# A change to a kernel

A Trainium2 kernel in Tile for eight cores. Each change is traced through the code before it is run; then its result is given, and at the end why.

## The inputs

From the reference program:

~~~python
kernel_name = 'mk_adaln_d1_jaxref_r8_888ff4'
~~~

The reference program's inputs, by name, type and shape, before any split over the cores:

~~~text
L0_attn_x: bfloat16 [1, 2048, 256]
L0_attn_rms_w: bfloat16 [256]
L0_attn_wq: bfloat16 [256, 256]
L0_attn_wk: bfloat16 [256, 64]
L0_attn_wv: bfloat16 [256, 64]
L0_attn_wo: bfloat16 [256, 256]
L0_ffn_gate_weight: bfloat16 [16, 256]
L0_ffn_e_score_correction_bias: bfloat16 [16]
L0_ffn_gate_w: bfloat16 [16, 128, 256]
L0_ffn_up_w: bfloat16 [16, 128, 256]
L0_ffn_down_w: bfloat16 [16, 256, 128]
L0_ffn_sh_gate_w: bfloat16 [256, 256]
L0_ffn_sh_up_w: bfloat16 [256, 256]
L0_ffn_sh_down_w: bfloat16 [256, 256]
L0_c: bfloat16 [1, 256]
L0_wmod: bfloat16 [256, 1536]
~~~

## The kernel

This version passes the check below.

~~~python
import ml_dtypes
import numpy as np
import concourse.bass as bass
from concourse import mybir
A = mybir.AluOpType
F = mybir.ActivationFunctionType
X = mybir.AxisListType.X
BF = mybir.dt.bfloat16
F32 = mybir.dt.float32
HF = mybir.dt.float16
AX8 = ("core_a", "core_b", "hbm")
NEG = -1e30
CFG = {'acp': ['V', 'V'], 'x2c': ['V', 'V'], 'dg': ['V', 'V'], 'h': ['V', 'V'], 'r2': ['A', 'P'], 'wdir': [(0, 3), (1, 1), (1, 3)], 'wpool': [(0, 3), (1, 5)]}
ORDER = """
max:0 xid:0 red:0:2 xid:1 vaug red:0:3 red:0:1 score:0 gate red:0:0 sub:0:2 natdg sub:0:1 exp:0:2 spin:21
spin:10 spin:14 exp:0:1 sub:0:3 spin:22 sub:0:0 exp:0:3 max:1 exp:0:0 gab red:1:2 spin:17 pack gbc red:1:3
spin:18 pv:0:1 packc red:1:0 pv:0:0 woG pv:0:2 pv:0:3 red:1:1 score:1 recip:0 at:0 sub:1:3 trigB sub:1:2
exp:1:3 atr:0 sub:1:1 acp:0 exp:1:2 sub:1:0 waitA aout:0 shw exp:1:1 spin:0 pv:1:2 bn:0 spin:1 exp:1:0 aggr:0
pv:1:1 x2c:0 pv:1:3 r2:0 dsh pv:1:0 spin:6 recip:1 table dg:0 spin:5 at:1 z2:0 h2:0:0 atr:1 spin:23 acp:1
h2:0:1 aout:1 waitB gu:0:3 bn:1 gu:0:2 aggr:1 silu:0:3 vadd:1 x2c:1 r2:1 logits:0 gu:0:4 silu:0:2 act:0:3
tanh:0 uc:0:2 gu:0:7 dg:1 rsc:0 R:0:0 silu:0:4 R:0:1 act:0:2 R:0:2 z2:1 R:0:3 uc:0:4 gu:0:8 R:0:4 h2:1:0
silu:0:7 act:0:4 R:0:5 gu:0:6 h2:1:1 silu:0:8 R:0:6 act:0:7 gu:0:1 silu:0:6 act:0:8 logits:1 uc:0:6 gu:1:1
R:0:7 silu:0:1 R:0:8 act:0:6 tanh:1 R:0:9 gu:1:5 uc:0:1 R:1:0 R:0:10 silu:1:1 R:1:1 rsc:1 R:1:2 gu:1:4 R:0:11
R:1:3 act:0:1 silu:1:5 R:1:4 act:1:1 gu:1:7 act:1:5 silu:1:4 R:1:5 R:0:12 gu:1:8 uc:1:4 R:1:6 R:0:13 silu:1:7
R:1:7 act:1:4 wtr:0 R:1:8 gu:1:0 uc:1:7 wcp:0 R:1:9 silu:1:8 act:1:7 R:1:10 gu:1:2 silu:1:0 act:1:8 gu:1:3
R:1:11 act:1:0 silu:1:2 R:1:12 gu:1:6 uc:1:2 R:1:13 silu:1:3 act:1:2 wb:1:0 silu:1:6 act:1:3 wb:1:3 wbc:1:0
wb:1:1 wei:1:7 down:1:0 uc:1:6 wei:1:3 wb:1:2 down:1:7 act:1:6 wei:1:1 wbc:1:2 wei:1:2 down:1:3 wei:1:8
down:1:1 down:1:2 wei:1:4 wei:1:5 down:1:8 wei:1:6 down:1:4 down:1:6 down:1:5 gu:0:5 fin:1 wei:0:8 wei:0:3
flush gu:0:0 wei:0:6 silu:0:5 wei:0:1 wei:0:4 down:0:8 silu:0:0 wei:0:7 down:0:1 act:0:5 down:0:6 act:0:0
down:0:7 down:0:3 wei:0:5 wei:0:2 down:0:0 down:0:5 down:0:2 down:0:4 fin:0
"""
def input_shard_spec():
    return {
        "L0_ffn_gate_w": (AX8, None, None),
        "L0_ffn_up_w": (AX8, None, None),
        "L0_ffn_down_w": (AX8, None, None),
        "L0_ffn_sh_gate_w": (AX8, None),
        "L0_ffn_sh_up_w": (AX8, None),
        "L0_ffn_sh_down_w": (AX8, None),
    }
def _tables():
    d = np.arange(16)
    inv = 1.0 / 10000.0 ** (np.arange(0, 16, 2) / 16.0)
    sgn = np.where(d % 2 == 0, -1.0, 1.0)
    rope = np.zeros((8, 128, 896), np.float32)
    mask = np.zeros((8, 128, 288 + 512), np.float32)
    i = np.arange(32)[:, None]
    for c in range(8):
        pos = 256 * c - 64 + np.arange(320)
        ang = np.maximum(pos, 0)[None, :] * inv[d // 2][:, None]
        cos, sin = np.cos(ang), np.sin(ang) * sgn[:, None]
        q = np.concatenate([0.25 * cos[:, 64:], -0.25 * sin[:, 64:]], 0)
        rope[c, :, 0:256] = np.tile(q, (4, 1))
        rope[c, :, 256:576] = np.tile(cos, (8, 1))
        rope[c, :, 576:896] = np.tile(np.concatenate([sin, -sin], 0), (4, 1))
        jj = np.arange(96)[None, :]
        for v in range(3):
            ok = (jj >= i) & (jj <= i + 64)
            if c == 0 and v < 2:
                ok = ok & (jj >= 64 - 32 * v)
            mask[c, :, 96 * v : 96 * v + 96] = np.tile(np.where(ok, 0.0, NEG), (4, 1))
        j = np.arange(128)[None, :]
        for v in range(2):
            for t in range(2):
                qi = 32 * t + i
                ok = (j >= qi) & (j <= qi + 64)
                if c == 0 and v == 0:
                    ok = ok & (j >= 64)
                o = 288 + (v * 2 + t) * 128
                mask[c, :, o : o + 128] = np.tile(np.where(ok, 0.0, NEG), (4, 1))
    ident = np.eye(128, dtype=np.float32)
    onehot = np.tile(np.eye(32, dtype=np.float32), (4, 4))
    const = np.concatenate([ident, onehot], 1)
    b = ml_dtypes.bfloat16
    return rope.astype(np.float16), mask.astype(b), const.astype(b)
def kernel(tc, ins, outs):
    nc = tc.nc
    S, V, G, T, SP = nc.scalar, nc.vector, nc.gpsimd, nc.tensor, nc.sync
    x_d = ins["L0_attn_x"][0]
    out = outs[0]
    rope_np, mask_np, const_np = _tables()
    rope_d = nc.inline_tensor(rope_np, name="rope_t")
    mask_d = nc.inline_tensor(mask_np, name="mask_t")
    const_d = nc.inline_tensor(const_np, name="const_t")
    with (
        tc.sbuf_pool(name="sb", bufs=1) as sb,
        tc.sbuf_pool(name="wk", bufs=3) as wk,
        tc.psum_pool(name="ps", bufs=8) as ps,
        tc.tile_pool(name="dr", bufs=1, space=bass.MemoryType.DRAM) as dr,
    ):
        def bank(name, dt=F32):
            return ps.tile([128, 512 if dt == F32 else 1024], dt, name=name, tag="bk")
        def sbt(shape, dt, name):
            return sb.tile(shape, dt, name=name)
        warm = sbt([128, 512], BF, "warm")
        G.memset(warm[:], 0.0)
        epsln = sbt([128, 2], F32, "epsln")
        G.memset(epsln[:, 0:1], 1e-5)
        G.memset(epsln[:, 1:2], 1e-6)
        mhalf = sbt([128, 1], F32, "mhalf")
        G.memset(mhalf[:], -0.5)
        onesm = sbt([128, 128], BF, "onesm")
        G.memset(onesm[:], 1.0 / 256.0)
        xh = sbt([128, 256], BF, "xh")
        G.memset(xh[64:128, :], 0.0)
        gs8 = sbt([128, 2, 8], F32, "gs8")
        G.memset(gs8[:], NEG)
        vaug = sbt([128, 4, 4, 17], HF, "vaug")
        G.memset(vaug[:], 1.0)
        S.preload_act_table_set("natural_log_exp_and_others")
        pid = SP.partition_id()
        xt = sbt([128, 2, 256], BF, "xt")
        const = sbt([128, 256], BF, "const")
        crt = sbt([128, 2], BF, "crt")
        rmt = sbt([128, 2], BF, "rmt")
        gwn = sbt([32, 128], BF, "gwn")
        wmod = sbt([128, 2, 1536], BF, "wmod")
        wm_d = ins["L0_wmod"].rearrange("(c p) n -> p c n", p=128)
        natg = sbt([128, 2, 256], BF, "natg")
        natu = sbt([128, 2, 256], BF, "natu")
        natd = sbt([128, 2, 2, 128], BF, "natd")
        nats = sbt([96, 256], BF, "nats")
        wq = sbt([128, 2, 256], BF, "wq")
        wkb = sbt([128, 2, 64], BF, "wkb")
        wvb = sbt([128, 2, 64], BF, "wvb")
        wo = sbt([128, 2, 256], BF, "wo")
        rope = sbt([128, 896], HF, "rope")
        mask = sbt([128, 800], BF, "mask")
        biasb = sbt([128, 16], BF, "biasb")
        S.dma_start(out=wmod[:, :, 0:512], in_=wm_d[:, :, 0:512])
        S.dma_start(out=crt[:], in_=ins["L0_c"].rearrange("o (c p) -> p (o c)", p=128))
        S.dma_start(out=const[:], in_=const_d[:])
        SP.dma_start(out=xt[:], in_=x_d[bass.ds(pid * 256, 256), :].rearrange("(t p) f -> p t f", p=128))
        SP.dma_start(out=xh[0:64, :], in_=x_d[bass.ds(((pid + 7) % 8) * 256 + 192, 64), :])
        SP.dma_start(out=rmt[:], in_=ins["L0_attn_rms_w"].rearrange("(c p) -> p c", p=128))
        SP.dma_start(out=wkb[:], in_=ins["L0_attn_wk"].rearrange("(c p) n -> p c n", p=128))
        SP.dma_start(out=wq[:], in_=ins["L0_attn_wq"].rearrange("(c p) n -> p c n", p=128))
        SP.dma_start(out=rope[:], in_=rope_d[bass.ds(pid, 1)].rearrange("o p w -> (o p) w"))
        SP.dma_start(out=wvb[:], in_=ins["L0_attn_wv"].rearrange("(c p) n -> p c n", p=128))
        SP.dma_start(out=natg[:], in_=ins["L0_ffn_gate_w"].rearrange("n f h -> f n h"))
        SP.dma_start(out=natu[:], in_=ins["L0_ffn_up_w"].rearrange("n f h -> f n h"))
        SP.dma_start(out=wmod[:, :, 512:1536], in_=wm_d[:, :, 512:1536])
        SP.dma_start(out=mask[:], in_=mask_d[bass.ds(pid, 1)].rearrange("o p w -> (o p) w"))
        SP.dma_start(out=nats[0:32, :], in_=ins["L0_ffn_sh_gate_w"][:])
        SP.dma_start(out=nats[32:64, :], in_=ins["L0_ffn_sh_up_w"][:])
        SP.dma_start(out=nats[64:96, :], in_=ins["L0_ffn_sh_down_w"][:])
        SP.dma_start(out=natd[:], in_=ins["L0_ffn_down_w"].rearrange("n (c p) f -> p n c f", p=128))
        SP.dma_start(out=wo[:], in_=ins["L0_attn_wo"].rearrange("(c p) n -> p c n", p=128))
        SP.dma_start(out=gwn[:], in_=ins["L0_ffn_gate_weight"].rearrange("n (c p) -> (n c) p", p=128))
        SP.dma_start(
            out=biasb[:], in_=ins["L0_ffn_e_score_correction_bias"][:].partition_broadcast(128)
        )
        ident = const[:, 0:128]
        idh = sbt([128, 128], HF, "idh")
        onehot = const[:, 128:256]
        wpkA = sbt([128, 1216], BF, "wpkA")
        wpkB = sbt([128, 512], BF, "wpkB")
        wallA = sbt([128, 8, 1216], BF, "wallA")
        wallB = sbt([128, 8, 512], BF, "wallB")
        fin = [sbt([128, 256], BF, f"fin{t}") for t in range(2)]
        every = [sbt([128, 8, 256], BF, f"every{t}") for t in range(2)]
        with tc.collective(
            replica_groups=[list(range(8))],
            shared_outs=[wallA[:], wallB[:], every[0][:], every[1][:]],
            sems=4,
        ) as cc, tc.manual_schedule(
            engines={mybir.EngineType.PE, mybir.EngineType.Activation, mybir.EngineType.DVE, mybir.EngineType.Pool}
        ):
            wps = bank("wps")
            def spin(k, n=256):
                for _ in range(k):
                    T.matmul(wps[:, 0:n], lhsT=warm[:, 0:128], rhs=warm[:, 0:n], start=True, stop=True)
            spin(11)
            ec = sbt([128, 2], F32, "ec")
            cs = sbt([128, 2], HF, "cs")
            S.activation(out=ec[:], in_=crt[:], func=F.Exp, scale=-1.0)
            S.activation(out=ec[:], in_=ec[:], func=F.Ln, bias=1.0)
            S.activation(out=ec[:], in_=ec[:], func=F.Exp, scale=-1.0)
            for c in range(2):
                S.mul(cs[:, c : c + 1], crt[:, c : c + 1], ec[:, c : c + 1])
            modp = bank("modp")
            for k, j in enumerate((0, 1, 2, 3)):
                for c in range(2):
                    T.matmul(modp[:, k : k + 1], lhsT=wmod[:, c, j * 128 : j * 128 + 128], rhs=cs[:, c : c + 1], start=c == 0, stop=c == 1)
            spin(6)
            st = sbt([128, 3, 6], F32, "st")
            mv = sbt([128, 3, 2], F32, "mv")
            for k, src in enumerate((xt[:, 0, :], xt[:, 1, :], xh[:])):
                V.bn_stats(out=st[:, k, :], in_=src)
            for k in range(3):
                V.bn_aggr(out=mv[:, k, :], in_=st[:, k, :])
            rstd = sbt([128, 3], F32, "rstd")
            S.activation(out=rstd[:], in_=mv[:, :, 1], func=F.Ln, bias=epsln[:, 0:1])
            S.activation(out=rstd[:], in_=rstd[:], func=F.Exp, scale=-0.5)
            xc = sbt([128, 3, 256], HF, "xc")
            dg = sbt([128, 3, 128], HF, "dg")
            for k, src in enumerate((xt[:, 0, :], xt[:, 1, :], xh[:])):
                V.tensor_scalar(out=xc[:, k, :], in0=src, scalar1=mv[:, k, 0:1], scalar2=None, op0=A.subtract)
            for k in range(3):
                V.tensor_scalar(out=dg[:, k, :], in0=ident, scalar1=rstd[:, k : k + 1], scalar2=None, op0=A.mult)
            moda = sbt([128, 2, 2], F32, "moda")
            modr = sbt([128, 2, 2], F32, "modr")
            V.tensor_copy(out=moda[:, 0, :], in_=modp[:, 0:2])
            V.tensor_scalar(out=moda[:, 1, :], in0=modp[:, 2:4], scalar1=1.0, scalar2=None, op0=A.add)
            V.tensor_tensor(out=modr[:], in0=moda[:], in1=rmt[:].unsqueeze(1).broadcast_to([128, 2, 2]), op=A.mult)
            wqA = sbt([128, 4, 2, 4, 2, 16], HF, "wqA")
            wkA = sbt([128, 2, 2, 4, 2, 16], HF, "wkA")
            wks = wkb[:].rearrange("p c (g d) -> p (c g) d", g=4)
            wkd = wkA[:].rearrange("p a c g u d -> p a u (c g) d")
            for a in range(2):
                G.tensor_copy(out=wkd[:, a, a], in_=wks)
                for e in range(2):
                    G.tensor_copy(out=wkd[:, a, 1 - a, :, e::2], in_=wks[:, :, 1 - e :: 2])
            wqs = wq[:].rearrange("p c (g r d) -> p r (c g) d", g=4, r=4)
            wqd = wqA[:].rearrange("p r c g s d -> p s r (c g) d")
            G.tensor_copy(out=wqd[:, 0], in_=wqs)
            G.tensor_copy(out=idh[:], in_=ident)
            biasp = sbt([128, 16], F32, "biasp")
            G.tensor_scalar(out=biasp[:], in0=biasb[:], scalar1=0.5, scalar2=None, op0=A.add)
            zT = [bank(f"zT{c}") for c in range(2)]
            zS = [bank(f"zS{c}") for c in range(2)]
            for z, c in ((zT, 1), (zS, 0), (zT, 0), (zS, 1)):
                if True:
                    cc_ = slice(c * 128, c * 128 + 128)
                    T.matmul(z[c][:, 64:192], lhsT=xc[:, 0, cc_], rhs=dg[:, 0, :], start=True, stop=True)
                    T.matmul(z[c][:, 192:320], lhsT=xc[:, 1, cc_], rhs=dg[:, 1, :], start=True, stop=True)
                    T.matmul(z[c][:, 0:64], lhsT=xc[0:64, 2, cc_], rhs=dg[0:64, 2, 0:64], start=True, stop=True)
            hT = sbt([128, 2, 320], HF, "hT")
            sq = sbt([128, 2, 320], BF, "sq")
            for c in range(2):
                S.activation(out=sq[:, c, :], in_=zS[c][:, 0:320], func=F.Square, scale=moda[:, 1, c : c + 1], bias=moda[:, 0, c : c + 1])
                V.tensor_scalar(out=hT[:, 1 - c, :], in0=zT[1 - c][:, 0:320], scalar1=modr[:, 1, 1 - c : 2 - c], scalar2=modr[:, 0, 1 - c : 2 - c], op0=A.mult, op1=A.add)
            V.tensor_copy(out=wqd[:, 1], in_=wqs)
            kps = [bank("kA"), bank("kB")]
            qps = [bank("q0"), bank("q1")]
            msp = bank("msp")
            def kmm(s, c):
                T.matmul(kps[s][:, 0:320], lhsT=wkA[:, s, c].rearrange("p g u d -> p (g u d)"), rhs=hT[:, c, :], start=c == 1, stop=c == 0)
            def qmm(r):
                for c in range(2):
                    T.matmul(qps[r // 2][:, (r % 2) * 256 : (r % 2) * 256 + 256], lhsT=wqA[:, r, c].rearrange("p g s d -> p (g s d)"), rhs=hT[:, c, 64:320], start=c == 0, stop=c == 1)
            kmm(0, 1)
            kmm(1, 1)
            pw0 = bank("pw0", BF)
            for n in range(2):
                for c in range(2):
                    T.transpose(pw0[:, (n * 2 + c) * 128 : (n * 2 + c + 1) * 128], natg[:, n, c * 128 : c * 128 + 128], ident)
            kmm(0, 0)
            kmm(1, 0)
            for c in range(2):
                T.matmul(msp[:, 0:320], lhsT=onesm[:], rhs=sq[:, c, :], start=c == 0, stop=c == 1)
            for n in range(2):
                for c in range(2):
                    o = 512 + (n * 2 + c) * 128
                    T.transpose(pw0[:, o : o + 128], natu[:, n, c * 128 : c * 128 + 128], ident)
            qmm(2)
            qmm(3)
            qmm(0)
            qmm(1)
            modq = bank("modq")
            for k in range(8):
                for c in range(2):
                    T.matmul(modq[:, k : k + 1], lhsT=wmod[:, c, (4 + k) * 128 : (5 + k) * 128], rhs=cs[:, c : c + 1], start=c == 0, stop=c == 1)
            vps = bank("vp")
            for b in range(4):
                for c in range(2):
                    T.matmul(vps[:, 256 + b : 257 + b], lhsT=sq[:, c, 64 * b : 64 * b + 128], rhs=onesm[:, 0:1], start=c == 0, stop=c == 1)
            for b in range(4):
                for c in range(2):
                    T.matmul(vps[:, b * 64 : b * 64 + 64], lhsT=hT[:, c, 64 * b : 64 * b + 128], rhs=wvb[:, c, :], start=c == 0, stop=c == 1)
            lnms = sbt([128, 320], F32, "lnms")
            rs2 = sbt([128, 320], HF, "rs2")
            S.activation(out=lnms[:], in_=msp[:, 0:320], func=F.Ln, bias=epsln[:, 1:2])
            S.activation(out=rs2[:], in_=lnms[:], func=F.Exp, scale=-0.5)
            q1s = sbt([128, 512], HF, "q1s")
            S.copy(out=q1s[:], in_=qps[1][:])
            modb = sbt([128, 8], F32, "modb")
            S.copy(out=modb[:], in_=modq[:, 0:8])
            S.copy(out=wpkA[:, 0:1024], in_=pw0[:, 0:1024])
            rs2c = sbt([128, 4], F32, "rs2c")
            S.activation(out=rs2c[:], in_=vps[:, 256:260], func=F.Ln, bias=epsln[:, 1:2])
            S.activation(out=rs2c[:], in_=rs2c[:], func=F.Exp, scale=-0.5)
            k1 = sbt([128, 320], HF, "k1")
            k2 = sbt([128, 320], HF, "k2")
            khat = sbt([128, 320], HF, "khat")
            V.tensor_tensor(out=k1[:], in0=kps[0][:, 0:320], in1=rope[:, 256:576], op=A.mult)
            V.tensor_tensor(out=k2[:], in0=kps[1][:, 0:320], in1=rope[:, 576:896], op=A.mult)
            V.tensor_tensor(out=k1[:], in0=k1[:], in1=k2[:], op=A.add)
            qtab = sbt([128, 256], HF, "qtab")
            V.tensor_tensor(out=qtab[:], in0=rope[:, 0:256], in1=rs2[:, 64:320], op=A.mult)
            V.tensor_tensor(out=khat[:], in0=k1[:], in1=rs2[:], op=A.mult)
            qhat = sbt([128, 8, 4, 32], HF, "qhat")
            def op_qh(t):
                cs_ = slice(4 * t, 4 * t + 4)
                for h, srcq in ((0, qps[0]), (1, q1s)):
                    V.tensor_tensor(
                        out=qhat[:, cs_, 2 * h : 2 * h + 2, :].rearrange("p c r q -> p r c q"),
                        in0=srcq[:].rearrange("p (r c q) -> p r c q", r=2, c=8)[:, :, cs_],
                        in1=qtab[:].rearrange("p (c q) -> p c q", c=8)[:, cs_].unsqueeze(1).broadcast_to([128, 2, 4, 32]),
                        op=A.mult,
                    )
            def op_vaug():
                V.tensor_tensor(
                    out=vaug[:, :, :, 0:16], in0=vps[:, 0:256].rearrange("p (b g d) -> p b g d", b=4, g=4),
                    in1=rs2c[:].unsqueeze(2).unsqueeze(3).broadcast_to([128, 4, 4, 16]), op=A.mult,
                )
            op_qh(0)
            op_qh(1)
            modc = modb[:].rearrange("p (a b) -> p a b", a=4)[:, 0::3]
            cbp = sbt([128, 2], F32, "cbp")
            gs = sbt([128, 2, 2], F32, "gs")
            gm = sbt([128, 2, 2], F32, "gm")
            gcol = sbt([128, 2, 2], F32, "gcol")
            gch = sbt([128, 2, 2], HF, "gch")
            G.tensor_scalar(out=cbp[:], in0=modb[:, 4:6], scalar1=1.0, scalar2=None, op0=A.add)
            G.tensor_scalar(out=gs[:], in0=modc, scalar1=0.0, scalar2=0.5, op0=A.is_ge, op1=A.subtract)
            G.tensor_scalar(out=gm[:], in0=modc, scalar1=-1.0, scalar2=0.25, op0=A.mult, op1=A.max)
            def op_gate():
                V.tensor_tensor(out=gm[:], in0=gm[:], in1=modc, op=A.max)
                V.scalar_tensor_tensor(out=gcol[:], in0=gm[:], scalar=2.0, in1=gs[:], op0=A.mult, op1=A.mult)
                G.tensor_copy(out=gch[:], in_=gcol[:])
            natdg = sbt([128, 2, 2, 128], BF, "natdg")
            def op_natdg():
              for c in range(2):
                G.tensor_scalar(out=natdg[:, :, c, :], in0=natd[:, :, c, :], scalar1=gcol[:, 1, c : c + 1], scalar2=None, op0=A.mult)
            pws = bank("pws", BF)
            for c in range(2):
                T.transpose(pws[:, c * 96 : c * 96 + 96], nats[0:96, c * 128 : c * 128 + 128], const[0:96, 0:96])
            T.transpose(pws[:, 256:288], gwn[:], const[0:32, 0:32])
            S.copy(out=wpkA[:, 1024:1216], in_=pws[:, 0:192])
            gwT = sbt([128, 2, 16], BF, "gwT")
            S.copy(out=gwT[:], in_=pws[:, 256:288].rearrange("p (n c) -> p c n", c=2))
            wincA = cc.remote_dma_broadcast_einops(wallA[:], wpkA[:], remote_sem=cc.sems[0], repeat="R p f -> S p R f")
            gabS = sbt([128, 512], HF, "gabS")
            gbc = gabS[:, 256:512]
            woG = sbt([128, 2, 256], HF, "woG")
            wincB = []
            B_ = {}
            def op_gab():
                B_["gab"] = gab = bank("gab")
                for k in range(4):
                    T.matmul(gab[:, k * 128 : k * 128 + 128], lhsT=gch[:, k // 2, k % 2 : k % 2 + 1].broadcast_to([128, 128]), rhs=idh[:], start=True, stop=True)
            def op_woG():
                G.tensor_tensor(out=woG[:], in0=wo[:], in1=gabS[:, 0:256].unsqueeze(1).broadcast_to([128, 2, 256]), op=A.mult)
            def op_gbc():
                S.copy(out=gabS[:], in_=B_["gab"][:])
            def op_pack():
                B_["pw1"] = pw1 = bank("pw1", BF)
                for n in range(2):
                    for c in range(2):
                        o = (n * 2 + c) * 128
                        T.transpose(pw1[:, o : o + 128], natdg[:, n, c, :], ident)
            def op_packc():
                S.copy(out=wpkB[:], in_=B_["pw1"][:, 0:512])
            def op_trigB():
                wincB.append(cc.remote_dma_broadcast_einops(wallB[:], wpkB[:], remote_sem=cc.sems[3], repeat="R p f -> S p R f"))
            def op_waitA():
                cc.wait_inc(cc.sems[0], wincA, acquire=[wallA[:]])
            def op_waitB():
                cc.wait_inc(cc.sems[3], wincB[0], acquire=[wallB[:]])
            def op_table():
                S.preload_act_table_set("silu_and_others")
            negm = sbt([128, 8, 4], BF, "negm")
            mb = {}
            def op_max(t):
                gg = range(4)
                mb.update({(t, g): bank(f"mx{t}{g}") for g in gg})
                for ci in range(4):
                    c32 = 4 * t + ci
                    v = min(c32, 2)
                    for g in gg:
                        rows = slice(32 * g, 32 * g + 32)
                        T.matmul(
                            mb[t, g][:, ci * 96 : ci * 96 + 96],
                            lhsT=qhat[rows, c32].rearrange("p r q -> p (r q)"),
                            rhs=khat[rows, 32 * c32 : 32 * c32 + 96],
                            start=ci == 0, stop=False, skip_group_check=True, tile_position=(32 * g, 0),
                        )
                    for g in gg:
                        rows = slice(32 * g, 32 * g + 32)
                        T.matmul(
                            mb[t, g][:, ci * 96 : ci * 96 + 96],
                            lhsT=onehot[rows, :], rhs=mask[rows, 96 * v : 96 * v + 96],
                            start=False, stop=True, skip_group_check=True, tile_position=(32 * g, 0),
                        )
            def op_red(t, g):
                V.tensor_reduce(out=negm[:, 4 * t : 4 * t + 4, g], in_=mb[t, g][:, 0:384].rearrange("p (c k) -> p c k", c=4), axis=X, op=A.max, negate=True)
            sp = {}
            def op_score(t):
                gg = range(4)
                for g in gg:
                    sp[t, g] = bank(f"sc{t}{g}")
                for cj in range(2):
                    c64 = 2 * t + cj
                    for g in gg:
                        rows = slice(32 * g, 32 * g + 32)
                        T.matmul(
                            sp[t, g][:, cj * 256 : cj * 256 + 256],
                            lhsT=khat[rows, 64 * c64 : 64 * c64 + 128],
                            rhs=qhat[rows, 2 * c64 : 2 * c64 + 2].rearrange("p u r q -> p r u q"),
                            start=cj == 0, stop=False, skip_group_check=True, tile_position=(32 * g, 0),
                        )
                    for u in range(2):
                        o = 288 + (min(c64, 1) * 2 + u) * 128
                        for g in gg:
                            rows = slice(32 * g, 32 * g + 32)
                            T.matmul(
                                sp[t, g][:, cj * 256 : cj * 256 + 256].rearrange("p (r u q) -> p u r q", u=2, q=32)[:, u],
                                lhsT=mask[rows, o : o + 128], rhs=onehot[rows, :],
                                start=False, stop=False, skip_group_check=True, tile_position=(32 * g, 0),
                            )
            pts = {}
            def op_sub(t, g):
                for cj in range(2):
                    for u in range(2):
                        c32 = 4 * t + 2 * cj + u
                        T.matmul(
                            sp[t, g][:, cj * 256 : cj * 256 + 256].rearrange("p (r u q) -> p u r q", u=2, q=32)[:, u],
                            lhsT=negm[:, c32, g : g + 1].broadcast_to([128, 128]), rhs=ident,
                            start=False, stop=True, skip_group_check=True,
                        )
            def op_exp(t, g):
                pts[t, g] = wk.tile([128, 2, 4, 64], HF, name=f"pt{g}", bufs=2)
                S.activation(out=pts[t, g][:].rearrange("p c r q -> p (c r q)"), in_=sp[t, g][:], func=F.Exp)
            x2 = {}
            pvb = {}
            def op_pv(t, g):
                if t not in pvb:
                    pvb[t] = bank(f"pv{t}")
                for r in range(4):
                    for cj in range(2):
                        T.matmul(
                            pvb[t][64 * cj : 64 * cj + 64, (g * 4 + r) * 17 : (g * 4 + r) * 17 + 17],
                            lhsT=pts[t, g][:, cj, r, :], rhs=vaug[:, 2 * t + cj, g, :],
                            start=True, stop=True, skip_group_check=True, tile_position=(0, 64 * cj),
                        )
            def two(shape, dt, name):
                return [sbt(shape, dt, f"{name}{t}") for t in range(2)]
            rden, at, aT = two([128, 16], F32, "rden"), two([128, 16, 16], HF, "at"), two([128, 2, 128], HF, "aT")
            st2, mv2, r2 = two([128, 6], F32, "st2"), two([128, 2], F32, "mv2"), two([128, 1], F32, "r2")
            nmu, x2c, dg2 = two([128, 1], F32, "nmu"), two([128, 256], HF, "x2c"), two([128, 128], HF, "dg2")
            h2T = two([128, 2, 128], HF, "h2T")
            def op_recip(t):
                V.reciprocal(out=rden[t][:], in_=pvb[t][:, 0:272].rearrange("p (h d) -> p h d", d=17)[:, :, 16])
            def op_at(t):
                pvv = pvb[t][:, 0:272].rearrange("p (h d) -> p h d", d=17)
                V.tensor_tensor(out=at[t][:], in0=pvv[:, :, 0:16], in1=rden[t][:].unsqueeze(2).broadcast_to([128, 16, 16]), op=A.mult)
            def op_atr(t):
                B_["atp", t] = atp = bank(f"atp{t}", HF)
                atf = at[t][:].rearrange("p h d -> p (h d)")
                for c in range(2):
                    T.transpose(atp[:, c * 128 : c * 128 + 128], atf[:, c * 128 : c * 128 + 128], idh[:])
            def op_acp(t):
                dst, src = aT[t][:].rearrange("p c q -> p (c q)"), B_["atp", t][:, 0:256]
                if CFG["acp"][t] == "A":
                    S.copy(out=dst, in_=src)
                else:
                    V.tensor_copy(out=dst, in_=src)
            def op_xid(t):
                x2[t] = bank(f"x2_{t}")
                if t == 1:
                    T.matmul(x2[t][:, 256:512], lhsT=warm[:, 0:128], rhs=warm[:, 0:256], start=True, stop=False, skip_group_check=True)
                T.matmul(x2[t][:, 0:256], lhsT=ident, rhs=xt[:, t, :], start=True, stop=False, skip_group_check=True)
            def op_spin(k):
                T.matmul(x2[1][:, 256:512], lhsT=warm[:, 0:128], rhs=warm[:, 0:256], start=False, stop=True, skip_group_check=True)
            def op_aout(t):
                for c in range(2):
                    T.matmul(x2[t][:, 0:256], lhsT=aT[t][:, c, :], rhs=woG[:, c, :], start=False, stop=c == 1, skip_group_check=True)
            def op_bn(t):
                V.bn_stats(out=st2[t][:], in_=x2[t][:, 0:256])
            def op_aggr(t):
                V.bn_aggr(out=mv2[t][:], in_=st2[t][:])
            def op_vadd(t):
                V.tensor_scalar(out=r2[t][:], in0=mv2[t][:, 1:2], scalar1=1e-5, scalar2=None, op0=A.add)
            def op_r2(t):
                if CFG["r2"][t] == "P":
                    G.tensor_tensor(out=r2[t][:], in0=r2[t][:], in1=mhalf[:], op=A.pow)
                else:
                    S.activation(out=r2[t][:], in_=mv2[t][:, 1:2], func=F.Ln, bias=epsln[:, 0:1])
                    S.activation(out=r2[t][:], in_=r2[t][:], func=F.Exp, scale=-0.5)
            def op_nm(t):
                V.tensor_scalar(out=nmu[t][:], in0=mv2[t][:, 0:1], scalar1=-1.0, scalar2=None, op0=A.mult)
            def op_x2c(t):
                if CFG["x2c"][t] == "A":
                    S.activation(out=x2c[t][:], in_=x2[t][:, 0:256], func=F.Identity, bias=nmu[t][:])
                else:
                    V.tensor_scalar(out=x2c[t][:], in0=x2[t][:, 0:256], scalar1=mv2[t][:, 0:1], scalar2=None, op0=A.subtract)
            def op_dg(t):
                if CFG["dg"][t] == "A":
                    S.mul(dg2[t][:], ident, r2[t][:])
                else:
                    V.tensor_scalar(out=dg2[t][:], in0=ident, scalar1=r2[t][:], scalar2=None, op0=A.mult)
            z2p = {}
            def op_z2(t):
                split = CFG["h"][t] == "A"
                z0 = bank(f"z2p{t}")
                z2p[t, 0] = z0[:, 0:128]
                z2p[t, 1] = bank(f"z2q{t}")[:, 0:128] if split else z0[:, 128:256]
                for c in range(2):
                    T.matmul(z2p[t, c], lhsT=x2c[t][:, c * 128 : c * 128 + 128], rhs=dg2[t][:], start=True, stop=True)
            def op_h2(t, c):
                if c == 1 and CFG["h"][t] == "A":
                    S.activation(out=h2T[t][:, c, :], in_=z2p[t, c], func=F.Identity, scale=cbp[:, c : c + 1], bias=modb[:, 2 + c : 3 + c])
                else:
                    V.tensor_scalar(out=h2T[t][:, c, :], in0=z2p[t, c], scalar1=cbp[:, c : c + 1], scalar2=modb[:, 2 + c : 3 + c], op0=A.mult, op1=A.add)
            wbs = sbt([128, 2, 16, 128], BF, "wbs")
            lgp = {}
            def op_logits(t):
                lgp[t] = bank(f"lgp{t}")
                for c in range(2):
                    T.matmul(lgp[t][:, 0:16], lhsT=h2T[t][:, c, :], rhs=gwT[:, c, :], start=c == 0, stop=c == 1)
            rops, wgts = {}, {}
            def op_rsc(t):
                G.tensor_scalar(out=rops[t][0][:], in0=rops[t][1][:], scalar1=0.5, scalar2=0.5, op0=A.mult, op1=A.add)
            def op_R(t, i):
                rops[t][2][i]()
            def op_tanh(t):
                def f(n, name):
                    return sbt([128, n], F32, f"{name}{t}")
                th, sc, sfc, mx, sm, g1, g2 = f(16, "th"), f(16, "sc"), f(16, "sfc"), f(8, "mx"), f(8, "sm"), f(4, "g1"), f(4, "g2")
                top, pen, msk, t4, sel, den = f(8, "top"), f(4, "pen"), f(16, "msk"), f(8, "t4"), f(16, "sel"), f(1, "den")
                wgt = sbt([128, 16], BF, f"wgt{t}")
                S.activation(out=th[:], in_=lgp[t][:, 0:16], func=F.Tanh, scale=0.5)
                wgts[t] = wgt
                pr = sfc[:].rearrange("p (g a e) -> p (g a) e", g=4, a=2)
                mxv = mx[:].rearrange("p (g a) -> p g a", a=2)
                smv = sm[:].rearrange("p (g a) -> p g a", a=2)
                g4 = gs8[:, t, 0:4]
                rops[t] = sc, th, [
                    lambda: V.scalar_tensor_tensor(out=sfc[:], in0=th[:], scalar=0.5, in1=biasp[:], op0=A.mult, op1=A.add),
                    lambda: V.tensor_tensor(out=mx[:], in0=pr[:, :, 0], in1=pr[:, :, 1], op=A.max),
                    lambda: V.tensor_tensor(out=sm[:], in0=pr[:, :, 0], in1=pr[:, :, 1], op=A.add),
                    lambda: V.tensor_tensor(out=g1[:], in0=mxv[:, :, 0], in1=mxv[:, :, 1], op=A.add),
                    lambda: V.tensor_tensor(out=g2[:], in0=smv[:, :, 0], in1=smv[:, :, 1], op=A.max),
                    lambda: V.tensor_tensor(out=g4, in0=g1[:], in1=g2[:], op=A.max),
                    lambda: V.max(out=top[:], in_=gs8[:, t, :]),
                    lambda: V.tensor_scalar(out=pen[:], in0=g4, scalar1=top[:, 1:2], scalar2=NEG, op0=A.is_lt, op1=A.mult),
                    lambda: V.tensor_tensor(
                        out=msk[:].rearrange("p (g e) -> p g e", g=4), in0=sfc[:].rearrange("p (g e) -> p g e", g=4),
                        in1=pen[:].unsqueeze(2).broadcast_to([128, 4, 4]), op=A.add,
                    ),
                    lambda: V.max(out=t4[:], in_=msk[:]),
                    lambda: V.scalar_tensor_tensor(out=sel[:], in0=msk[:], scalar=t4[:, 3:4], in1=sc[:], op0=A.is_ge, op1=A.mult, accum_out=den[:]),
                    lambda: V.tensor_scalar(out=den[:], in0=den[:], scalar1=1e-20, scalar2=None, op0=A.add),
                    lambda: V.reciprocal(out=den[:], in_=den[:]),
                    lambda: V.tensor_scalar(out=wgt[:], in0=sel[:], scalar1=den[:], scalar2=2.5, op0=A.mult, op1=A.mult),
                ]
            wscr = [dr.tile([16, 128], BF, name=f"wscr{t}") for t in range(2)]
            def op_wtr(t):
                B_["wt", t] = bank(f"wtp{t}", BF)
                T.transpose(B_["wt", t][0:16, 0:128], wgts[t][:], ident)
            def op_wcp(t):
                wT = sbt([16, 128], BF, f"wT{t}")
                V.tensor_copy(out=wT[:], in_=B_["wt", t][0:16, 0:128])
                SP.dma_start(out=wscr[t][:], in_=wT[:])
                SP.dma_start(
                    out=wbs[:, t].rearrange("p n k -> p (n k)"),
                    in_=wscr[t][:].rearrange("n k -> (n k)").partition_broadcast(128),
                )
            def op_wb(t, q):
                B_["wb", t, q] = wb = bank(f"wb{t}{q}")
                for k in range(4):
                    e = 4 * q + k
                    T.matmul(wb[:, k * 128 : k * 128 + 128], lhsT=wgts[t][:, e : e + 1].broadcast_to([128, 128]), rhs=ident, start=True, stop=True)
            def op_wbc(t, q):
                S.copy(out=wbs[:, t, 4 * q : 4 * q + 4].rearrange("p n k -> p (n k)"), in_=B_["wb", t, q][:])
            shw = sbt([128, 2, 2, 256], BF, "shw")
            dsh = sbt([128, 2, 256], BF, "dsh")
            NP = 9
            def op_shw():
                for c in range(2):
                    G.tensor_copy(
                        out=shw[:, :, c, :].rearrange("p k (r f) -> p k r f", r=8),
                        in_=wallA[:, :, 1024 + c * 96 : 1024 + c * 96 + 64].rearrange("p r (k f) -> p k r f", k=2),
                    )
            def op_dsh():
                for e in range(2):
                    G.tensor_tensor(
                        out=dsh[:, e, :].rearrange("p (r f) -> p r f", r=8), in0=wallA[:, :, 1024 + e * 96 + 64 : 1024 + e * 96 + 96],
                        in1=gbc.rearrange("p (r f) -> p r f", r=8), op=A.mult,
                    )
            def wslice(p, kind, e, c):
                if p == 0:
                    return shw[:, kind, c, 128 * e : 128 * e + 128]
                o = kind * 512 + (e * 2 + c) * 128
                return wallA[:, p - 1, o : o + 128]
            def dslice(p, e):
                if p == 0:
                    return dsh[:, e, :]
                return wallB[:, p - 1, e * 256 : e * 256 + 256]
            act = [sbt([128, NP, 256], BF, f"act{t}") for t in range(2)]
            acw = [sbt([128, NP, 256], BF, f"acw{t}") for t in range(2)]
            gu = {}
            def op_gu(t, p):
                bk = gu[t, p] = bank(f"gu{t}{p}")
                for kind in range(2):
                    for e in range(2):
                        o = (2 * kind + e) * 128
                        for c in range(2):
                            T.matmul(bk[:, o : o + 128], lhsT=wslice(p, kind, e, c), rhs=h2T[t][:, c, :], start=c == 0, stop=c == 1)
            s_, u_ = {}, {}
            def op_silu(t, p):
                s_[t, p] = wk.tile([128, 256], BF, name="s_", bufs=6)
                S.activation(out=s_[t, p][:], in_=gu[t, p][:, 0:256], func=F.Silu)
            def op_uc(t, p):
                u_[t, p] = wk.tile([128, 256], BF, name="u_", bufs=6)
                S.copy(out=u_[t, p][:], in_=gu[t, p][:, 256:512])
            def op_act(t, p):
                if (t, p) in u_:
                    G.tensor_tensor(out=act[t][:, p, :], in0=u_[t, p][:], in1=s_[t, p][:], op=A.mult)
                else:
                    V.tensor_tensor(out=act[t][:, p, :], in0=gu[t, p][:, 256:512], in1=s_[t, p][:], op=A.mult)
            def op_wei(t, p):
                q, k = (p - 1) // 2, (2 * p - 2) % 4
                e3 = "p (e k) -> p e k"
                direct = (t, q) in CFG["wdir"] and ("wb", t, q) in B_
                if direct:
                    w = B_["wb", t, q][:, k * 128 : k * 128 + 256].rearrange(e3, e=2)
                else:
                    w = wbs[:, t, 2 * p - 2 : 2 * p, :]
                eng = G if (t, p) in CFG["wpool"] and not direct else V
                eng.tensor_tensor(out=acw[t][:, p, :].rearrange(e3, e=2), in0=act[t][:, p, :].rearrange(e3, e=2), in1=w, op=A.mult)
            def op_down(t, p):
                a = act[t] if p == 0 else acw[t]
                for e in range(2):
                    T.matmul(x2[t][:, 0:256], lhsT=a[:, p, e * 128 : e * 128 + 128], rhs=dslice(p, e), start=False, stop=e == 1, skip_group_check=True)
            incs = []
            def op_fin(t):
                S.copy(out=fin[t][:], in_=x2[t][:, 0:256])
                incs.append((t, cc.remote_dma_broadcast_einops(every[t][:], fin[t][:], remote_sem=cc.sems[1 + t], repeat="R p f -> S p R f")))
            def flush():
                t, inc = incs.pop(0)
                cc.wait_inc(cc.sems[1 + t], inc, acquire=[every[t][:]])
                SP.dma_start(out=out[0].rearrange("(r t p) f -> t p r f", r=8, t=2)[t], in_=every[t][:])
            table = {k[3:]: f for k, f in locals().items() if k.startswith("op_")}
            for item in ORDER.split():
                name, *args = item.split(":")
                if name == "flush":
                    flush()
                else:
                    table[name](*map(int, args))
            flush()
~~~

## The check

Each version is built for the chip and then run in the instruction-level simulator with its race detector on. The run must end, and the outputs must be finite and agree with the reference within bounds. A version can fail by a data race, a semaphore race, a deadlock, NaN or inf, wrong values, a read of memory that it has not written, or a refusal by the build. The simulator fills memory that was never written with NaN and refuses most reads of bytes that still belong to an earlier tile. Tile gives a tile its slot at its first write; tiles of one tag take their slots in the order in which the code first writes them, while other ready work may be reordered; a deadlock over slots is found when the kernel is built.

## Change 1, to the kernel above

~~~diff
--- before.py
+++ after.py
@@ -2,6 +2,7 @@
 import numpy as np
 import concourse.bass as bass
 from concourse import mybir
+from concourse.libnrt import PhysicalAddress, get_dma_mask_from_physical
 A = mybir.AluOpType
 F = mybir.ActivationFunctionType
 X = mybir.AxisListType.X
@@ -11,6 +12,7 @@
 AX8 = ("core_a", "core_b", "hbm")
 NEG = -1e30
 CFG = {'acp': ['V', 'V'], 'x2c': ['V', 'V'], 'dg': ['V', 'V'], 'h': ['V', 'V'], 'r2': ['A', 'P'], 'wdir': [(0, 3), (1, 1), (1, 3)], 'wpool': [(0, 3), (1, 5)]}
+LAST = 0
 ORDER = """
 max:0 xid:0 red:0:2 xid:1 vaug red:0:3 red:0:1 score:0 gate red:0:0 sub:0:2 natdg sub:0:1 exp:0:2 spin:21
 spin:10 spin:14 exp:0:1 sub:0:3 spin:22 sub:0:0 exp:0:3 max:1 exp:0:0 gab red:1:2 spin:17 pack gbc red:1:3
@@ -312,6 +314,7 @@
             gm = sbt([128, 2, 2], F32, "gm")
             gcol = sbt([128, 2, 2], F32, "gcol")
             gch = sbt([128, 2, 2], HF, "gch")
+            G.memset(every[LAST][:], 0.0)
             G.tensor_scalar(out=cbp[:], in0=modb[:, 4:6], scalar1=1.0, scalar2=None, op0=A.add)
             G.tensor_scalar(out=gs[:], in0=modc, scalar1=0.0, scalar2=0.5, op0=A.is_ge, op1=A.subtract)
             G.tensor_scalar(out=gm[:], in0=modc, scalar1=-1.0, scalar2=0.25, op0=A.mult, op1=A.max)
@@ -625,7 +628,25 @@
                 for e in range(2):
                     T.matmul(x2[t][:, 0:256], lhsT=a[:, p, e * 128 : e * 128 + 128], rhs=dslice(p, e), start=False, stop=e == 1, skip_group_check=True)
             incs = []
+            def fin_to_rank0(t):
+                S.copy(out=every[t][:, 0, :], in_=x2[t][:, 0:256])
+                for arm in tc.SwitchCoreId([mybir.EngineType.Pool], n=256):
+                    pa, rank = arm.pa, arm.logical % 8
+                    chip = [PhysicalAddress.from_rid_pnc(pa.rid, c, pa.node_id) for c in range(8)]
+                    by_rank = {a.to_logical() % 8: a for a in chip}
+                    dst = by_rank[0]
+                    masks = {r: get_dma_mask_from_physical(a.phys, dst.phys) for r, a in by_rank.items()}
+                    if rank:
+                        cc.remote_dma(
+                            every[t][:, rank, :], every[t][:, 0, :], remote_sem=cc.sems[1 + t],
+                            pid=dst.pnc, routing_id=dst.rid, dma_engine_mask=masks[rank],
+                        )
+                    else:
+                        cc.wait_inc(cc.sems[1 + t], sum(masks[r].bit_count() for r in range(1, 8)), acquire=[every[t][:]])
+                SP.dma_start(out=out[0].rearrange("(r t p) f -> t p r f", r=8, t=2)[t], in_=every[t][:])
             def op_fin(t):
+                if t == LAST:
+                    return fin_to_rank0(t)
                 S.copy(out=fin[t][:], in_=x2[t][:, 0:256])
                 incs.append((t, cc.remote_dma_broadcast_einops(every[t][:], fin[t][:], remote_sem=cc.sems[1 + t], repeat="R p f -> S p R f")))
             def flush():
@@ -639,4 +660,3 @@
                     flush()
                 else:
                     table[name](*map(int, args))
-            flush()
~~~

### Trace

1. The hunks, in order.
 - An import of `PhysicalAddress` and `get_dma_mask_from_physical` is added.
 - `LAST = 0` is added as a module constant.
 - `G.memset(every[LAST][:], 0.0)` is placed on Pool before the `cbp` instruction. It touches `every[0]`, shape [128, 8, 256] BF.
 - `fin_to_rank0(t)` is added. It uses `every[0]`, `x2[0]`, `cc.sems[1]`, a Pool switch over core ids, and `out` rows with t=0. `op_fin(0)` now returns through it.
 - The trailing `flush()` is removed.

2. Does the item list still match the queue `incs`? The order ends `fin:1 wei:0:8 wei:0:3 flush ... down:0:4 fin:0`. `fin:1` has t=1, which differs from `LAST`, so it appends one entry. `flush` pops it, waits on `cc.sems[2]` and stores `every[1]`. `fin:0` appends nothing, so a second `flush()` would pop an empty list. Its wait and its store reappear inside `fin_to_rank0`, on `cc.sems[1]` and `every[0]`. Nothing is lost from the list.

3. Names. The `table` comprehension takes only names beginning with `op_`, so `fin_to_rank0` is not an item. `op_fin` reaches it as a closure defined earlier. `LAST` is global. `fin[0]` now has no write and no read.

4. Operands of the new compute instructions. The memset writes SBUF on Pool, which is permitted because only PSUM is closed to that engine. `S.copy(out=every[t][:, 0, :], in_=x2[t][:, 0:256])` reads 256 fp32 columns of one PSUM bank and writes 256 bf16 per partition to SBUF. That matches the old copy into `fin[0]` in shape and dtype. The source of the send is 512 contiguous bytes per partition. `every[0]` already existed, so no space is added.

5. Local order of memset and copy. The memset is issued early in Pool order, and the copy comes much later on ScalarE. Both write `every[0]` slot 0, and Tile sees this write-after-write on one tile and places a semaphore. On every core, slot 0 then holds the core's own [128, 256] result.

6. Could the memset on rank 0 land after a peer's remote write into rank 0's `every[0]`? Tile's local tracking does not see a peer's write, so here the order is sought in data.
 - On rank 0 the memset precedes `op_natdg` in the manually scheduled Pool queue. Both cover all 128 partitions, so each Q7 core finishes its 16 partitions of the memset before its share of `natdg`. The Trainium skill's GPSIMD page warns that consecutive Pool instructions do not synchronise different cores. Here each core follows only its own partitions, and an instruction completes when all eight cores are done.
 - `natdg` feeds `op_pack` on PE, then `op_packc` into `wpkB`, then `op_trigB`, which broadcasts `wpkB` to all cores.
 - A peer runs `waitB` with `acquire=[wallB[:]]`, then `down:0:1` to `down:0:8` read `wallB` through `dslice`. Those accumulate in `x2[0]`, and the copy and send follow.
 The peer's slice of `wallB` from rank 0 therefore follows rank 0's memset. The chain orders the memset before any arrival.

7. First trip, rank 1. The copy fills slot 0 locally, and Pool sends `every[0][:, 0, :]` to slot 1 of rank 0. Middle trip, rank 4: the destination is slot 4. Last trip, rank 7: slot 7. Rank 0 sends nothing, and its own slot 0 is written by its own ScalarE. The eight writers on rank 0 hit eight disjoint slots of 512 bytes per partition.

8. Slot order. The output view `(r t p) f -> t p r f` with r=8 takes slot r as rank r, and rank r loaded rows from `pid * 256`. The send uses `arm.logical % 8`. With replica group `list(range(8))` this equals `pid` if logical numbering follows partition id. The line that fixes that equality is not printed.

9. Semaphore count. The wait on rank 0 is the sum over r=1..7 of `masks[r].bit_count()`, and each sender passes the same `masks[rank]`. The DMA page says each participating SDMA engine posts +1 after its data. If one increment is posted per masked engine, the total is exact only when every sender has landed. The bodies of `remote_dma` and the mask helper are not printed, but sender and waiter use the same expression. No other increment of `cc.sems[1]` remains, since the `fin:0` broadcast is gone and `fin:1` uses `cc.sems[2]`.

10. Is there a hang? Ranks 1 to 7 take the sending arm and do not wait on `cc.sems[1]`. Rank 0 waits on seven senders, and none of them depends on an output of rank 0 beyond `wallA`, `wallB` and the `fin:1` broadcast, all issued earlier. There is no cycle.

11. The final store. On rank 0 the SP read of `every[0]` follows the wait, which names `acquire=[every[t][:]]`. On ranks 1 to 7 it reads slot 0 (copied) and slots 1 to 7. Are those NaN? The memset covers all 2048 columns, so they are zero and finite. The send names `every[t][:, rank, :]` as destination, which is at most an extra local dependency.

12. Are the values right? Rank 0 stores the full t=0 rows. Ranks 1 to 7 store their own result in rank 0's rows and zeros in the others. If the comparison covers every core's `out`, this is wrong values. The printed lines do not say which core's output is compared, and the stated check does not settle it. Only the naming and the zero fill show that the design expects the result on rank 0 and finite data elsewhere.

13. Weighing. No data race, semaphore race, hang or unwritten read follows from the printed lines. The riskiest new access is the peers' write into `every[0]` beside rank 0's memset, closed by the `natdg`, `wpkB`, `waitB` and `down` chain. What is left is the comparison of outputs on ranks 1 to 7, which would give F, and the unseen arm and mask helpers. A pass is the forecast, with F the leading alternative.

Verdict before the run: it passes the check (chance of passing: 66 in 100).

### Result

The version passed the check.

## Why change 1 passed

A near version failed with a data race:

~~~text
concourse.bass_interp.WorkerRaceCondition: Worker process crashed during simulation: 1 (exit code 1)
Worker 1 raised bass_rust.RaceCondition: Multi-core race on every0_168: prior op issued by core 0, current op issued by core 7 (detected on core 0)
WRITE(every0_168) without proper synchronization with prior op WRITE(every0_168) which is core 0 Pool instruction #30, but this WRITE is only synchronized with core 0 Pool instructions through #28.
Prior Instruction I-635 :  PL Memset out=[dt.bfloat16@every0_168_set:[[2048, 128], [1, 2048]]] mode=Const constant=0  layer=timed_kernel
[cut]
~~~

From that version to this one:

~~~diff
--- before.py
+++ after.py
@@ -17,5 +17,5 @@
 max:0 xid:0 red:0:2 xid:1 vaug red:0:3 red:0:1 score:0 gate red:0:0 sub:0:2 natdg sub:0:1 exp:0:2 spin:21
 spin:10 spin:14 exp:0:1 sub:0:3 spin:22 sub:0:0 exp:0:3 max:1 exp:0:0 gab red:1:2 spin:17 pack gbc red:1:3
-spin:18 pv:0:1 packc red:1:0 pv:0:0 woG pv:0:2 pv:0:3 red:1:1 score:1 recip:0 at:0 sub:1:3 trigB zero sub:1:2
+spin:18 pv:0:1 packc red:1:0 pv:0:0 woG pv:0:2 pv:0:3 red:1:1 score:1 recip:0 at:0 sub:1:3 trigB sub:1:2
 exp:1:3 atr:0 sub:1:1 acp:0 exp:1:2 sub:1:0 waitA aout:0 shw exp:1:1 spin:0 pv:1:2 bn:0 spin:1 exp:1:0 aggr:0
 pv:1:1 x2c:0 pv:1:3 r2:0 dsh pv:1:0 spin:6 recip:1 table dg:0 spin:5 at:1 z2:0 h2:0:0 atr:1 spin:23 acp:1
@@ -315,4 +315,5 @@
             gcol = sbt([128, 2, 2], F32, "gcol")
             gch = sbt([128, 2, 2], HF, "gch")
+            G.memset(every[LAST][:], 0.0)
             G.tensor_scalar(out=cbp[:], in0=modb[:, 4:6], scalar1=1.0, scalar2=None, op0=A.add)
             G.tensor_scalar(out=gs[:], in0=modc, scalar1=0.0, scalar2=0.5, op0=A.is_ge, op1=A.subtract)
@@ -355,6 +356,4 @@
             def op_packc():
                 S.copy(out=wpkB[:], in_=B_["pw1"][:, 0:512])
-            def op_zero():
-                G.memset(every[LAST][:], 0.0)
             def op_trigB():
                 wincB.append(cc.remote_dma_broadcast_einops(wallB[:], wpkB[:], remote_sem=cc.sems[3], repeat="R p f -> S p R f"))
~~~

The riskiest place is the peers' write into core 0's `every[0]` after core 0's own `G.memset(every[LAST][:], 0.0)`. Core 0's Tile does not order its memset against a peer's write; here the order travels by data.

In this version the memset is placed before `cbp` in the Pool program, ahead of `natdg` and of both broadcasts. `natdg` feeds `pack`, `packc`, `wpkB` and `trigB`. On a peer, `cc.wait_inc` only declares a count (settled fact), and it is the later reads of `wallB` that wait for it. `dslice` makes those reads in `down:0:1` to `down:0:8`, which feed `x2[0]`, the copy and the send. The send therefore follows core 0's memset.

The near version called `zero` directly after `trigB`. Its memset still preceded the `fin:1` send, but no peer needs `every[1]` before its t=0 send. The message fits this: core 7's write knows core 0's Pool "through #28", while the memset is "#30". Instruction #28 is likely one shortly before the `trigB` send.

The deciding rule comes from the message and the code: of its sender's instructions, a send orders only those that preceded it and were known complete when it was issued, as the memset is here through `natdg`, `pack` and `packc`.

On a chip. No chip run of this version is shown, and a pass in the simulator leaves that open.

The trace in hindsight. The forecast was right, and step 6 decided it with the chain from the memset through `natdg`, `wpkB` and `wallB` to the peer's send. The near version confirms that step.

Step 10 is false in "do not wait on `cc.sems[1]`": the `SP.dma_start` stands after the join, so on ranks 1 to 7 it waits for the largest total over the arms, and the join pads their count. There is still no hang.

Recounted: 8 slots of 256 make 2048 columns, as the message prints, and rank 0 counts seven senders.

Steps 8, 9 and 12 rested on unprinted lines: the logical numbering, the mask helpers and which cores' outputs are compared. The pass settles these for the simulator: slots and counts agree, and zeros on ranks 1 to 7 are accepted, likely because only rank 0's output is compared.

To carry over. When a buffer that peers will write remotely is first cleared locally, check that the clear is known complete on its owner, by a wait, an explicit drain or a chain like `natdg`, `pack` and `packc` here, before a send whose arrival every peer's write depends on; that the clear merely precedes the send is not enough, and in this kernel a clear issued after the last such send, as in the near version, is unordered.
